# Transformer block with conditioned norms, 16-head attention and gated feed-forward

A Trainium2 kernel in Tile, and a series of changes to it. Each change is traced through the code, then its result is given.

The kernel normalises and modulates the tokens, projects queries, keys and values, runs softmax attention per unit `(b, hg, h)`, and then the output projection and a gated feed-forward. In the attention loop each step `k` makes one `prob` tile of `HG` heads by matmul and `AF.Exp`; `summed` adds the tiles into `accs[u]`, `weighted` multiplies them by the values, and the `normalize` functions divide one unit later. `InOrder` keeps the matmul, vector and scalar instructions in code order, while DMAs and `nc.gpsimd` work are ordered only by the tiles that they share and by slot waits. `later` puts calls on the queues `urgent` and `lazy`; `tick` traces one call, `flush` traces many, and `fresh` traces every queued call that holds the tile whose turn has come to be replaced. `Filler` spreads projection work over the loop and loads the next item when it starts the current one.

## The inputs

The reference program's inputs, by name, type and shape:

~~~text
x: float32 [4, 1024, 512]
cond_256: float32 [4, 128]
L0_cond_Wq: float32 [512, 512]
L0_cond_Wk: float32 [512, 512]
L0_cond_Wv: float32 [512, 512]
L0_cond_Wo: float32 [512, 512]
L0_cond_g1w: float32 [512, 128]
L0_cond_g1b: float32 [512]
L0_cond_b1w: float32 [512, 128]
L0_cond_b1b: float32 [512]
L0_cond_g2w: float32 [512, 128]
L0_cond_g2b: float32 [512]
L0_cond_b2w: float32 [512, 128]
L0_cond_b2b: float32 [512]
L0_cond_gate_w: float32 [2048, 512]
L0_cond_hid_w: float32 [2048, 512]
L0_cond_out_w: float32 [512, 2048]
~~~

## The kernel

This version passes the check below.

~~~python
import math
from collections import deque
from contextlib import ExitStack
import concourse.bass as bass
import concourse.tile as tile
from concourse import mybir
from concourse.masks import make_identity
from concourse._compat import with_exitstack
F32 = mybir.dt.float32
F32R = mybir.dt.float32r
I32 = mybir.dt.int32
AF = mybir.ActivationFunctionType
ALU = mybir.AluOpType
AX = mybir.AxisListType
PSUM = bass.MemoryType.PSUM
DRAM = bass.MemoryType.DRAM
P = 128
EPS = 1e-6
N_HEADS = 16
NB = 512
def raw(ap):
    return ap.bitcast(F32)
class InOrder:
    def __init__(self, tc, engine):
        self.tc, self.engine, self.before = tc, engine, None
    def __getattr__(self, name):
        call = getattr(self.engine, name)
        def ordered(*args, **kwargs):
            made = call(*args, **kwargs)
            ins = getattr(made, "ins", made)
            if self.before is not None:
                self.tc.add_manual_dep(
                    ins,
                    self.before,
                    mybir.DependencyInfo(mybir.DependencyClass.NoSync, mybir.DependencyReason.DATA),
                    reason="order",
                )
            self.before = ins.name
            return made
        return ordered
class Filler:
    def __init__(self):
        self.items, self.pieces, self.loaded = deque(), deque(), False
    def add(self, item):
        self.items.append(item)
    def left(self):
        return len(self.pieces) + sum(len(pieces) for _, pieces in self.items)
    def step(self):
        if not self.pieces:
            if not self.items:
                return
            load, pieces = self.items.popleft()
            if not self.loaded:
                load()
            self.pieces.extend(pieces)
            self.loaded = bool(self.items)
            if self.items:
                self.items[0][0]()
        self.pieces.popleft()()
@with_exitstack
def tile_cond_transformer_block(
    ctx: ExitStack,
    tc: tile.TileContext,
    x: bass.AP,
    cond_t: bass.AP,
    mod_w: bass.AP,
    mod_b: bass.AP,
    qk_w: bass.AP,
    vo_w: bass.AP,
    ffn_w: bass.AP,
    out: bass.AP,
):
    nc = tc.nc
    pe = InOrder(tc, nc.tensor)
    dve = InOrder(tc, nc.vector)
    act = InOrder(tc, nc.scalar)
    B, L, D = x.shape
    NF = ffn_w.shape[0]
    C = D // P
    DH = D // N_HEADS
    HG = P // DH
    T = L // P
    NH = L // NB
    TB = NB // P
    NT = B * T
    NBLK = NT // TB
    SCALE = 1.0 / math.sqrt(DH)
    KROWS = 3 * DH
    const = ctx.enter_context(tc.tile_pool(name="const", bufs=1))
    dram = ctx.enter_context(tc.tile_pool(name="dram", bufs=1, space=DRAM))
    keep = ctx.enter_context(tc.tile_pool(name="keep", bufs=2))
    ps = ctx.enter_context(tc.tile_pool(name="ps", bufs=2, space=PSUM))
    ident = const.tile([P, P], F32, tag="ident", name="ident")
    make_identity(nc, ident)
    ones = const.tile([P, DH], F32, tag="ones", name="ones")
    dve.memset(ones, 1.0)
    ssq1 = const.tile([P, NT], F32, tag="ssq1", name="ssq1")
    inv1 = const.tile([P, NT], F32, tag="inv1", name="inv1")
    def dram_tile(shape, name: str):
        return dram.tile(shape, F32, tag=name, name=name)
    x1_d = [dram_tile([P, D], f"x1d{t}") for t in range(NT)]
    ffn_d = [dram_tile([P, 2, 3 * D], f"ffnd{f}") for f in range(NF)]
    mod_d = [dram_tile([B, 2, D], f"modd{n}") for n in range(2)]
    def x_rows(ap: bass.AP, t: int):
        return ap[t // T, (t % T) * P : (t % T + 1) * P, :]
    urgent, lazy, count = [], [], {}
    def later(call, tiles, slow: bool = False):
        (lazy if slow else urgent).append((call, {id(t): t for t in tiles}))
    def run(queue, w):
        queue.remove(w)
        w[0]()
    def fresh(pool, shape, dtype, tag: str, name: str, bufs: int):
        tiles = count.setdefault(tag, [])
        if len(tiles) >= bufs:
            for queue in (urgent, lazy):
                for w in [w for w in queue if id(tiles[-bufs]) in w[1]]:
                    run(queue, w)
        tiles.append(pool.tile(shape, dtype, tag=tag, name=name, bufs=bufs))
        return tiles[-1]
    def bank(name: str, shape=(P, NB)):
        return fresh(ps, list(shape), F32, "w", name, 2)
    def tick():
        for queue in (urgent, lazy):
            if queue:
                run(queue, queue[0])
                return
    def flush(until=lambda: False):
        while (urgent or lazy) and not until():
            tick()
    def split(hi, lo, src):
        act.copy(hi, src)
        dve.tensor_tensor(lo, src, raw(hi), ALU.subtract)
    def inverse_rms(r, ssq, name: str):
        n = ssq.shape[1]
        v, w = (const.tile([P, NT], F32, tag=f"rs{k}", name=f"{name}_{k}")[:, :n] for k in range(2))
        dve.tensor_scalar(v, ssq, 1.0 / D, EPS, ALU.mult, ALU.add)
        half = w.bitcast(I32)
        dve.tensor_scalar(half, v.bitcast(I32), 1, None, ALU.logical_shift_right)
        dve.tensor_scalar(r.bitcast(I32), half, -1.0, float(0x5F3759DF), ALU.mult, ALU.add)
        for _ in range(4):
            dve.tensor_tensor(w, r, r, ALU.mult)
            dve.tensor_tensor(w, w, v, ALU.mult)
            dve.tensor_scalar(w, w, -0.5, 1.5, ALU.mult, ALU.add)
            dve.tensor_tensor(r, r, w, ALU.mult)
    def condition(sb, norm: int, b: int, name: str):
        gb = sb.tile([P, 2, D], F32, tag="gb", name=f"gb{name}", bufs=1)
        nc.sync.dma_start(
            out=gb.rearrange("p s d -> p (s d)"),
            in_=mod_d[norm][b : b + 1].rearrange("o s d -> o (s d)").to_broadcast([P, 2 * D]),
        )
        return gb
    def scaled(xt, inv, gb):
        dve.scalar_tensor_tensor(xt, xt, inv, gb[:, 0], ALU.mult, ALU.mult)
        nc.gpsimd.tensor_tensor(xt, xt, gb[:, 1], ALU.add)
    def turned(norm: int, t: int, xn, yh, yl, done: set):
        pt = bank(f"pn{norm}_{t}", (P, C, P))
        for c in range(C):
            pe.transpose(pt[:, c], xn[:, c * P : (c + 1) * P], ident)
        act.copy(yh, pt)
        def rest():
            dve.tensor_tensor(yl, pt, raw(yh), ALU.subtract)
            done.add((norm, t))
        later(rest, (pt,))
    def three(out_ap, wh, wl, mh, ml, first: bool, last: bool):
        pe.matmul(out_ap, wl, mh, start=first, stop=False)
        pe.matmul(out_ap, wh, ml, start=False, stop=False)
        pe.matmul(out_ap, wh, mh, start=False, stop=last)
    turned_t = set()
    def need(norm: int, block: int):
        flush(lambda: all((norm, block * TB + i) in turned_t for i in range(TB)))
    fill = Filler()
    def fill_step():
        tick()
        fill.step()
    phase = ExitStack()
    phase_ps = ExitStack()
    early = ExitStack()
    sb = phase.enter_context(tc.tile_pool(name="sb", bufs=2))
    pj = early.enter_context(tc.tile_pool(name="pj", bufs=2, side="right"))
    ps_st = phase_ps.enter_context(tc.tile_pool(name="ps_st", bufs=2, space=PSUM))
    ps_s = phase_ps.enter_context(tc.tile_pool(name="ps_s", bufs=3, space=PSUM))
    ps_av = phase_ps.enter_context(tc.tile_pool(name="ps_av", bufs=1, space=PSUM))
    EB = 3
    kst = [sb.tile([P, HG, L], F32R, tag=f"kst{i}", name=f"kst{i}", bufs=1) for i in range(2)]
    for k in kst:
        nc.gpsimd.memset(raw(k[KROWS : KROWS + 1]), 1.0)
    qk_d, o_d, v_d = {}, {}, {}
    for b in range(B):
        for h in range(NH):
            o_d[b, h] = dram_tile([P, C, 2, NB], f"od{b}_{h}")
            for hg in range(C):
                for which in range(2):
                    qk_d[b, hg, which, h] = dram_tile([2, DH, HG, NB], f"qkd{b}_{hg}_{which}_{h}")
        v_d[b] = dram_tile([P, T, D], f"vd{b}")
    wqk_d = {(i, hg): dram_tile([P, 2 * D], f"wqkd{i}_{hg}") for i in range(2) for hg in range(C)}
    made = set()
    stored = set()
    got = {}
    yT, gbs = {}, {}
    def item_norm(b: int, h: int):
        xt = []
        t0 = b * T + h * TB
        def load():
            for i in range(TB):
                xt.append(pj.tile([P, D], F32, tag="xt", name=f"xt{t0 + i}", bufs=TB))
                nc.sync.dma_start(out=xt[i], in_=x_rows(x, t0 + i))
            if h == 0 and b:
                gbs[b] = condition(pj, 0, b, f"1_{b}")
        def begin():
            if b == 0:
                for i in range(TB):
                    scr = fresh(sb, [P, D], F32, "stage", f"sq1_{t0 + i}", 2)
                    act.activation(scr, xt[i], AF.Square, accum_out=ssq1[:, t0 + i : t0 + i + 1])
                inverse_rms(inv1[:, t0 : t0 + TB], ssq1[:, t0 : t0 + TB], f"ir1_{h}")
            yT[b, h] = pj.tile([P, 2, C, NB], F32R, tag="yT", name=f"yT{b}_{h}", bufs=2)
            prepare(0)
            prepare(1)
        def prepare(i: int):
            scaled(xt[i], inv1[:, t0 + i : t0 + i + 1], gbs[b])
        def one(i: int):
            if i + 2 < TB:
                prepare(i + 2)
            cols = slice(i * P, (i + 1) * P)
            turned(0, t0 + i, xt[i], yT[b, h][:, 0, :, cols], yT[b, h][:, 1, :, cols], turned_t)
        return load, [begin] + [lambda i=i: one(i) for i in range(TB)]
    def item_qk(b: int, hg: int, which: int):
        wt, pp = [], {}
        def load():
            name = f"{b}_{hg}_{which}"
            wt.append(pj.tile([P, 2, C, P], F32R, tag="wqk", name=f"wqk{name}", bufs=2))
            flat = wt[0].rearrange("p s c m -> p (s c m)")
            if (which, hg) in made:
                nc.sync.dma_start(out=raw(flat), in_=wqk_d[which, hg])
            else:
                made.add((which, hg))
                st = fresh(sb, [P, D], F32, "stage", f"st{name}", 2)
                nc.sync.dma_start(out=st, in_=qk_w[which, hg])
                split(flat[:, :D], flat[:, D:], st)
                nc.sync.dma_start(out=wqk_d[which, hg], in_=raw(flat))
        def piece(h: int, c: int):
            if c == 0:
                pp[h] = bank(f"pqk{b}_{hg}_{which}_{h}")
            need(0, b * NH + h)
            w, y = wt[0], yT[b, h]
            three(pp[h], w[:, 0, c], w[:, 1, c], y[:, 0, c], y[:, 1, c], c == 0, c == C - 1)
            if c < C - 1:
                return
            e = fresh(sb, [P, 2, NB], F32R, "e", f"qke{b}_{hg}_{which}_{h}", EB)
            scale = 1.0 if which else SCALE
            act.mul(e[:, 0], pp[h], scale)
            def rest():
                dve.scalar_tensor_tensor(e[:, 1], pp[h], scale, raw(e[:, 0]), ALU.mult, ALU.subtract)
                for j in range(HG):
                    nc.sync.dma_start(
                        out=qk_d[b, hg, which, h][:, :, j, :].rearrange("s p n -> p s n"),
                        in_=raw(e[j * DH : (j + 1) * DH]),
                    )
                if h == NH - 1:
                    stored.add((b, hg, which))
            later(rest, (pp[h], e))
        return load, [lambda h=h, c=c: piece(h, c) for h in range(NH) for c in range(C)]
    def item_vo(i: int):
        st = {}
        def fetch(c: int):
            if c < C:
                st[c] = fresh(sb, [P, D], F32, "stage", f"stvo{i}_{c}", 2)
                nc.sync.dma_start(out=st[c], in_=vo_w[i, c])
        def load():
            got[i] = keep.tile([P, 2, C, D], F32R, tag="wvo", name=f"wvo{i}", bufs=1)
            fetch(0)
        def piece(c: int):
            fetch(c + 1)
            split(got[i][:, 0, c], got[i][:, 1, c], st[c])
        return load, [lambda c=c: piece(c) for c in range(C)]
    def item_v(b: int, t: int):
        pp = []
        def piece(c: int):
            if c == 0:
                pp.append(bank(f"pv{b}_{t}"))
            need(0, b * NH + t // TB)
            wt, y = got[0], yT[b, t // TB]
            cols = slice(t % TB * P, (t % TB + 1) * P)
            three(pp[0], y[:, 0, c, cols], y[:, 1, c, cols], wt[:, 0, c], wt[:, 1, c], c == 0, c == C - 1)
            if c == C - 1:
                ve = fresh(keep, [P, D], F32, "xo", f"ve{b}_{t}", 2)
                act.copy(ve, pp[0])
                nc.sync.dma_start(out=v_d[b][:, t, :], in_=ve)
                if t == T - 1:
                    stored.add((b, "v"))
        return lambda: None, [lambda c=c: piece(c) for c in range(C)]
    def item_out(b: int, t: int):
        o, r, pp = [], [], []
        def load():
            assert (b, t // TB, "o") in stored
            o.append(keep.tile([P, C, 2, P], F32R, tag="ot", name=f"ot{b}_{t}"))
            cols = slice(t % TB * P, (t % TB + 1) * P)
            nc.sync.dma_start(
                out=raw(o[0]).rearrange("p c s n -> p (c s) n"),
                in_=o_d[b, t // TB][:, :, :, cols].rearrange("p c s n -> p (c s) n"),
            )
            r.append(fresh(keep, [P, D], F32, "xo", f"xo{b}_{t}", 2))
            nc.sync.dma_start(out=r[0], in_=x_rows(x, b * T + t))
        def piece(c: int):
            if c == 0:
                pp.append(bank(f"po{b}_{t}"))
            wt = got[1]
            three(pp[0], o[0][:, c, 0], o[0][:, c, 1], wt[:, 0, c], wt[:, 1, c], c == 0, c == C - 1)
            if c == C - 1:
                def rest():
                    dve.tensor_tensor(r[0], pp[0], r[0], ALU.add)
                    nc.sync.dma_start(out=x1_d[b * T + t], in_=r[0])
                    stored.add((b, t, "x1"))
                later(rest, (pp[0], r[0]))
        return load, [lambda c=c: piece(c) for c in range(C)]
    def split_ffn(f: int, a: int):
        st = fresh(sb, [P, D], F32, "stage", f"fst{f}_{a}", 2)
        nc.sync.dma_start(out=st, in_=ffn_w[f, :, a * D : (a + 1) * D])
        e = fresh(sb, [P, 2, D], F32R, "e", f"fse{f}_{a}", EB)
        act.copy(e[:, 0], st)
        def rest():
            dve.tensor_tensor(e[:, 1], st, raw(e[:, 0]), ALU.subtract)
            nc.sync.dma_start(out=ffn_d[f][:, :, a * D : (a + 1) * D], in_=raw(e))
        later(rest, (st, e), True)
    def square(t: int):
        st = fresh(sb, [P, D], F32, "stage", f"xs{t}", 2)
        nc.sync.dma_start(out=st, in_=x_rows(x, t))
        act.activation(st, st, AF.Square, accum_out=ssq1[:, t : t + 1])
        if t == NT - 1:
            inverse_rms(inv1[:, T:], ssq1[:, T:], "ir1")
    units = [(b, hg, h) for b in range(B) for hg in range(C) for h in range(NH)]
    NU = len(units)
    qst, vt = {}, {}
    def load_k(b: int, hg: int):
        assert (b, hg, 1) in stored
        k = kst[(b * C + hg) % 2]
        for h in range(NH):
            cols = slice(h * NB, (h + 1) * NB)
            src = qk_d[b, hg, 1, h].rearrange("s p j n -> (s p) j n")
            nc.sync.dma_start(out=raw(k[0:DH, :, cols]), in_=src[0:DH])
            nc.sync.dma_start(out=raw(k[DH:KROWS, :, cols]), in_=src)
    def load_v(b: int, hg: int):
        assert (b, "v") in stored
        vt[b, hg] = sb.tile([P, T, P], F32, tag="vt", name=f"vt{b}_{hg}")
        nc.sync.dma_start(out=vt[b, hg], in_=v_d[b][:, :, hg * P : (hg + 1) * P])
    def load_q(u: int):
        b, hg, h = units[u]
        q = sb.tile([P, HG, NB], F32R, tag="qst", name=f"qst{u}", bufs=3)
        assert (b, hg, 0) in stored
        src = qk_d[b, hg, 0, h].rearrange("s p j n -> (s p) j n")
        nc.sync.dma_start(out=raw(q[0 : 2 * DH]), in_=src)
        nc.sync.dma_start(out=raw(q[2 * DH : KROWS]), in_=src[0:DH])
        qst[u] = q
    nmax = {}
    NM = HG * TB * NH
    LEAD = 2 * HG
    def max_pass(n: int):
        u, n = divmod(n, NM)
        if u >= NU:
            return
        b, hg, _ = units[u]
        if n == 0:
            nmax[u] = sb.tile([P, 2, HG * TB], F32, tag="nmax", name=f"nmax{u}")
        half, j, qt = n % NH, n // NH // TB, n // NH % TB
        s = ps_s.tile([P, NB], F32, tag="s", name=f"s{u}_{n}")
        pe.matmul(
            s,
            qst[u][0:KROWS, j, qt * P : (qt + 1) * P],
            kst[(b * C + hg) % 2][0:KROWS, j, half * NB : (half + 1) * NB],
            start=True,
            stop=True,
        )
        dve.tensor_reduce(nmax[u][:, half, n // NH : n // NH + 1], s, AX.X, ALU.max, negate=True)
        if n == NM - 1:
            nm = sb.tile([P, HG * TB], F32, tag="nm", name=f"nm{u}")
            dve.tensor_tensor(nm, nmax[u][:, 0], nmax[u][:, 1], ALU.min)
            nmax[u] = nm
    def max_rows(u: int):
        pm = bank(f"pm{u}", (P, P))
        pe.transpose(pm[0 : HG * TB], nmax[u], ident)
        row = sb.tile([HG * TB, P], F32R, tag="row", name=f"row{u}")
        act.copy(row, pm[0 : HG * TB])
        rm = dram_tile([1, HG * NB], f"rm{u}")
        nc.sync.dma_start(out=rm.rearrange("o (p n) -> (o p) n", n=P), in_=raw(row))
        nc.sync.dma_start(out=raw(qst[u][KROWS : KROWS + 1]).rearrange("o j n -> o (j n)"), in_=rm)
    probs, accs, avs, recs = {}, {}, {}, {}
    def weights(u: int, k: int, j: int):
        b, hg, _ = units[u]
        if j == 0:
            probs[u, k] = fresh(sb, [P, HG, NB], F32, "prob", f"prob{u}_{k}", 3)
        st = ps_st.tile([P, NB], F32, tag="st", name=f"st{u}_{k}_{j}")
        pe.matmul(
            st,
            kst[(b * C + hg) % 2][0 : KROWS + 1, j, k * P : (k + 1) * P],
            qst[u][0 : KROWS + 1, j, :],
            start=True,
            stop=True,
        )
        act.activation(probs[u, k][:, j], st, AF.Exp)
    summed_t = set()
    POOLED = {k: HG for k in range(T)} | {1: 3, 4: 3, 5: 3, 6: 3, 7: 2}
    def summed(u: int, k: int):
        p = probs[u, k]
        if k == 0:
            return
        if k == 1:
            accs[u] = sb.tile([P, HG, NB], F32, tag="acc", name=f"acc{u}", bufs=1)
        a = accs[u]
        n = POOLED[k]
        before = a if k > 1 else probs[u, 0]
        nc.gpsimd.tensor_tensor(a[:, :n], before[:, :n], p[:, :n], ALU.add)
        for j in range(n, HG):
            def add(j=j):
                dve.tensor_tensor(a[:, j], before[:, j], p[:, j], ALU.add)
                summed_t.add((u, k, j))
            later(add, (before, p), True)
    def weighted(u: int, k: int):
        b, hg, h = units[u]
        if k == 0:
            avs[u] = ps_av.tile([P, NB], F32, tag="av", name=f"av{u}")
        for j in range(HG):
            pe.matmul(
                avs[u][j * DH : (j + 1) * DH],
                vt[b, hg][:, k, j * DH : (j + 1) * DH],
                probs[u, k][:, j],
                start=(k == 0),
                stop=(k == T - 1),
            )
        if k == T - 1:
            a = fresh(sb, [P, NB], F32, "avs", f"avs{u}", 1)
            act.copy(a, avs[u])
            avs[u] = a
    def normalize_sums(u: int):
        flush(lambda: all((u, k, j) in summed_t for k in POOLED for j in range(POOLED[k], HG)))
        pp = bank(f"psum{u}")
        for j in range(HG):
            pe.matmul(pp[j * DH : (j + 1) * DH], ones, accs[u][:, j], start=True, stop=True)
        sums = sb.tile([P, NB], F32, tag="sums", name=f"sums{u}", bufs=1)
        act.copy(sums, pp)
        few = sb.tile([P, NB // DH], F32, tag="few", name=f"few{u}")
        sd = dram_tile([HG, NB], f"sd{u}")
        nc.sync.dma_start(out=sd, in_=sums[0:P:DH])
        nc.sync.dma_start(out=few, in_=sd.rearrange("j (p f) -> (j p) f", p=DH))
        recs[u] = few
    def normalize_inverse(u: int):
        few = recs[u]
        dve.reciprocal(few, few)
        rd = dram_tile([P, NB // DH], f"rd{u}")
        nc.sync.dma_start(out=rd, in_=few)
        recs[u] = fresh(sb, [P, NB], F32, "recb", f"recb{u}", 1)
        rows = rd.rearrange("(j p) f -> j (p f)", p=DH).unsqueeze(1).to_broadcast([HG, DH, NB])
        nc.sync.dma_start(out=recs[u], in_=rows)
    def normalize(u: int):
        b, hg, h = units[u]
        o, rec = avs[u], recs[u]
        def scale():
            dve.tensor_tensor(o, o, rec, ALU.mult)
            e = fresh(sb, [P, 2, NB], F32R, "e", f"oe{u}", EB)
            act.copy(e[:, 0], o)
            def rest():
                dve.tensor_tensor(e[:, 1], o, raw(e[:, 0]), ALU.subtract)
                nc.sync.dma_start(out=o_d[b, h][:, hg], in_=raw(e))
                if hg == C - 1:
                    stored.add((b, h, "o"))
            later(rest, (o, e), True)
        later(scale, (o, rec), True)
    fh, flo, y2T, acc, twice = {}, {}, {}, {}, {}
    pools = {}
    def load_hi(f: int):
        fh[f] = pools["early" if f < 2 else "late"].tile([P, 3, D], F32R, tag=f"fh{f}", name=f"fh{f}", bufs=1)
        nc.sync.dma_start(out=raw(fh[f]).rearrange("p a d -> p (a d)"), in_=ffn_d[f][:, 0])
    def load_lo(n: int, f: int):
        lo = pools["early"].tile([P, 2, D], F32R, tag="gl", name=f"gl{n}_{f}")
        nc.sync.dma_start(out=raw(lo).rearrange("p a d -> p (a d)"), in_=ffn_d[f][:, 1, : 2 * D])
        lo2 = pools["early"].tile([P, D], F32R, tag="ol", name=f"ol{n}_{f}")
        nc.sync.dma_start(out=raw(lo2), in_=ffn_d[f][:, 1, 2 * D :])
        flo[n, f] = lo, lo2
    def item_norm2(n: int):
        xt, got2 = [], {}
        t0 = n * TB
        def load():
            pool = pools["early"]
            for i in range(TB):
                xt.append(pool.tile([P, D], F32, tag="x1", name=f"x1_{t0 + i}", bufs=TB))
                assert (t0 // T, t0 % T + i, "x1") in stored
                nc.sync.dma_start(out=xt[i], in_=x1_d[t0 + i])
            got2["gb"] = condition(pool, 1, n * TB // T, f"2_{n}")
        def begin():
            pool = pools["early"]
            ssq = pool.tile([P, TB], F32, tag="ssq", name=f"ssq2_{n}")
            got2["inv"] = pool.tile([P, TB], F32, tag="inv", name=f"inv2_{n}")
            for i in range(TB):
                scr = pool.tile([P, D], F32, tag="scr", name=f"sq2_{t0 + i}", bufs=1)
                act.activation(scr, xt[i], AF.Square, accum_out=ssq[:, i : i + 1])
            inverse_rms(got2["inv"], ssq, f"ir2_{n}")
            where = pools["late" if n % 2 else "early"]
            y2T[n] = where.tile([P, 2, C, NB], F32R, tag="y2T", name=f"y2T{n}", bufs=1)
            prepare(0)
            prepare(1)
        def prepare(i: int):
            scaled(xt[i], got2["inv"][:, i : i + 1], got2["gb"])
        def one(i: int):
            if i + 2 < TB:
                prepare(i + 2)
            cols = slice(i * P, (i + 1) * P)
            turned(1, t0 + i, xt[i], y2T[n][:, 0, :, cols], y2T[n][:, 1, :, cols], turned_t)
        return load, [begin] + [lambda i=i: one(i) for i in range(TB)]
    def item_residual(n: int):
        x1t = []
        def load():
            for i in range(TB):
                t = n * TB + i
                x1t.append(pools["early"].tile([P, D], F32, tag="x1", name=f"xb{t}", bufs=TB))
                nc.sync.dma_start(out=x1t[i], in_=x1_d[t])
                twice[t] = pools["late"].tile([P, D], F32, tag="xr", name=f"xr{t}", bufs=TB)
                nc.sync.dma_start(out=twice[t], in_=x_rows(x, t))
        def add():
            for i in range(TB):
                r = twice[n * TB + i]
                nc.gpsimd.tensor_tensor(r, r, x1t[i], ALU.add)
        return load, [add]
    def hidden(n: int, f: int, h, e):
        parts = []
        need(1, n)
        y = y2T[n]
        lo = flo[n, f][0]
        for a in range(2):
            pp = ps_h.tile([P, NB], F32, tag="h", name=f"ph{n}_{f}_{a}")
            for c in range(C):
                cols = slice(c * P, (c + 1) * P)
                three(pp, fh[f][:, a, cols], lo[:, a, cols], y[:, 0, c], y[:, 1, c], c == 0, c == C - 1)
            parts.append(pp)
        gate, hid = parts
        act.activation(h, gate, AF.Sigmoid)
        dve.tensor_tensor(h, gate, h, ALU.mult)
        dve.tensor_tensor(h, hid, h, ALU.mult)
        act.copy(e[:, 0], h)
        nc.gpsimd.tensor_tensor(e[:, 1], h, raw(e[:, 0]), ALU.subtract)
        return e
    def accumulate(n: int, f: int, e):
        if f == 0:
            acc[n] = [ps_acc.tile([P, D], F32, tag=f"acc{i}", name=f"acc{n}_{i}") for i in range(TB)]
        lo = flo[n, f][1]
        for i in range(TB):
            cols = slice(i * P, (i + 1) * P)
            three(acc[n][i], e[:, 0, cols], e[:, 1, cols], fh[f][:, 2], lo, f == 0, f == NF - 1)
            if f == NF - 1:
                t = n * TB + i
                res = twice.pop(t)
                dve.tensor_tensor(res, acc[n][i], res, ALU.add)
                nc.sync.dma_start(out=x_rows(out, t), in_=res)
    def item_switch():
        def switch():
            early.close()
            pools["early"] = ctx.enter_context(
                tc.tile_pool(name="early", bufs=2, side="right", reuse_waits="tile")
            )
            for f in range(2):
                load_hi(f)
                load_lo(0, f)
        return lambda: None, [switch]
    def both(*calls):
        return lambda: [call() for call in calls]
    def second_norm(n, k, q):
        kq = k[1][:C] + q[1][:C]
        pieces = n[1][:1]
        for i in range(TB):
            pieces += kq[2 * i : 2 * i + 2] + [n[1][1 + i]]
        return pieces + k[1][C:] + q[1][C:]
    def item_next(b: int):
        k, q, n = item_qk(b, C - 1, 1), item_qk(b, C - 1, 0), item_norm(b + 1, 0)
        n2, k2, q2 = item_norm(b + 1, 1), item_qk(b + 1, 0, 1), item_qk(b + 1, 0, 0)
        kq = k[1][C:] + q[1][C:]
        pieces = [both(q[0], k[1][0])] + k[1][1:C] + q[1][:C] + n[1][:1] + kq[:C]
        for i in range(TB):
            pieces += [both(n[1][1 + i], k2[0]) if i == 0 else n[1][1 + i], kq[C + i]]
        then = second_norm(n2, k2, q2)
        pieces[-1] = both(n2[0], pieces[-1])
        return lambda: (k[0](), n[0]()), pieces + [both(q2[0], then[0])] + then[1:]
    condT = const.tile([P, B], F32, tag="condT", name="condT")
    nc.scalar.dma_start(out=condT, in_=cond_t)
    n0 = item_norm(0, 0)
    n1, k0, q0 = item_norm(0, 1), item_qk(0, 0, 1), item_qk(0, 0, 0)
    n0[0]()
    modw = sb.tile([P, 4, D], F32, tag="prob", name="modw", bufs=3)
    modb = sb.tile([P, 4, D], F32, tag="prob", name="modb", bufs=3)
    for n in range(2):
        cols = slice(2 * n, 2 * n + 2)
        flat = slice(2 * n * D, (2 * n + 2) * D)
        nc.scalar.dma_start(out=modw[:, cols].rearrange("p s d -> p (s d)"), in_=mod_w[:, flat])
        nc.scalar.dma_start(
            out=modb[:, cols].rearrange("p s d -> p (s d)"), in_=mod_b[:, flat].to_broadcast([P, 2 * D])
        )
    cond0 = const.tile([P, P], F32, tag="cond0", name="cond0")
    dve.tensor_copy(cond0, condT[:, 0:1].to_broadcast([P, P]))
    gbs[0] = pj.tile([P, 2, D], F32, tag="gb", name="gb1_0", bufs=1)
    for s in range(2):
        pm = bank(f"pgb{s}")
        pe.matmul(pm, cond0, modw[:, s], start=True, stop=True)
        dve.tensor_tensor(gbs[0][:, s], pm, modb[:, s], ALU.add)
    item_w = item_vo(0)
    for item in (k0, q0, n1):
        item[0]()
    def conditions():
        rows = sb.tile([B, 4, D], F32, tag="prob", name="modr", bufs=3)
        for s in range(4):
            pm = bank(f"pmod{s}")
            pe.matmul(pm[0:B], condT, modw[:, s], start=True, stop=True)
            dve.tensor_tensor(rows[:, s], pm[0:B], modb[0:B, s], ALU.add)
        for n in range(2):
            nc.sync.dma_start(out=mod_d[n], in_=rows[:, 2 * n : 2 * n + 2])
    item_w[0]()
    for call in n0[1] + second_norm(n1, k0, q0):
        tick()
        call()
    flush()
    load_k(0, 0)
    load_q(0)
    for call in item_w[1]:
        call()
    for t in range(T):
        fill.add(item_v(0, t))
    for which in (1, 0):
        fill.add(item_qk(0, 1, which))
    todo = fill.left()
    done = 0
    for n in range(NM):
        if n == 0:
            for _ in range(2 * C):
                fill_step()
                done += 1
        max_pass(n)
        while done < 2 * C + (n + 1) * (todo - 2 * C - 8) // NM:
            fill_step()
            done += 1
    load_q(1)
    max_rows(0)
    load_v(0, 0)
    while done < todo:
        fill_step()
        done += 1
    conditions()
    flush()
    for n in range(NM, NM + LEAD):
        max_pass(n)
    for b in range(B):
        if b:
            for t in range(T):
                fill.add(item_v(b, t))
            if b == B - 1:
                fill.add(item_vo(1))
        for hg in range(1 if b else 2, C - 1 if b < B - 1 else C):
            for which in (1, 0):
                fill.add(item_qk(b, hg, which))
        if b < B - 1:
            fill.add(item_next(b))
    fill.add(item_switch())
    for b in range(B - 1):
        for t in range(T):
            fill.add(item_out(b, t))
    fill.add(item_norm2(0))
    total = fill.left()
    spent = 0
    squares = deque(range(T, NT))
    chunks = deque((f, a) for f in range(NF) for a in range(3))
    for u, (b, hg, h) in enumerate(units):
        nxt = divmod(b * C + hg + 1, C)
        for k in range(T):
            step = u * T + k
            due = -(-(step + 1) * total // (NU * T))
            for j in range(HG):
                tick()
                weights(u, k, j)
                max_pass(step * HG + j + NM + LEAD)
                if j == 1:
                    if u and k == 0:
                        summed(u - 1, T - 1)
                    if u and k == 4:
                        normalize_inverse(u - 1)
                    if u and k == 6:
                        normalize(u - 1)
                    if k == 6 and u + 1 < NU:
                        max_rows(u + 1)
                    if k:
                        weighted(u, k - 1)
                    elif u:
                        weighted(u - 1, T - 1)
                elif spent < due:
                    fill.step()
                    spent += 1
                if u and (k, j) == (1, 3):
                    normalize_sums(u - 1)
                if j == 0 and k:
                    summed(u, k - 1)
                if j in (1, 3) and squares:
                    square(squares.popleft())
                if j == 1 and u >= 3 and chunks and k % 4 == 1:
                    split_ffn(*chunks.popleft())
            if k == 1 and h == 0 and nxt[0] < B:
                load_k(*nxt)
            if k == 2 and h == 1 and nxt[0] < B:
                load_v(*nxt)
            if k == 3 and u + 2 < NU:
                load_q(u + 2)
    summed(NU - 1, T - 1)
    flush()
    weighted(NU - 1, T - 1)
    phase_ps.close()
    ps_h = ctx.enter_context(tc.tile_pool(name="ps_h", bufs=2, space=PSUM, reuse_waits="tile"))
    ps_acc = ctx.enter_context(tc.tile_pool(name="ps_acc", bufs=1, space=PSUM, reuse_waits="tile"))
    def hidden_in(pool, th: str, te: str, n: int, f: int, bufs: int = 2):
        h = fresh(pool, [P, NB], F32, th, f"h{n}_{f}", 2)
        e = fresh(pool, [P, 2, NB], F32R, te, f"he{n}_{f}", bufs)
        return hidden(n, f, h, e)
    e0 = hidden_in(sb, "stage", "e", 0, 0, EB)
    normalize_sums(NU - 1)
    normalize_inverse(NU - 1)
    e1 = hidden_in(sb, "stage", "e", 0, 1, EB)
    accumulate(0, 0, e0)
    normalize(NU - 1)
    flush()
    accumulate(0, 1, e1)
    phase.close()
    pools["late"] = late = ctx.enter_context(tc.tile_pool(name="late", bufs=2, reuse_waits="tile"))
    before = None
    for t in range(T):
        fill.add(item_out(B - 1, t))
    for n in range(NBLK):
        if n + 1 < NBLK:
            fill.add(item_norm2(n + 1))
        fill.add(item_residual(n))
        start = 2 if n == 0 else 0
        for f in range(start, NF):
            if n == 0:
                load_hi(f)
            load_lo(n, f)
            e = hidden_in(late, "h", "he", n, f)
            if before is not None:
                accumulate(*before)
            before = (n, f, e)
            tick()
            for _ in range(-(-fill.left() // max(NF - 2 - f, 1))):
                fill_step()
    accumulate(*before)
def kernel(**inputs):
    import numpy as np
    import concourse.bacc as bacc
    from concourse.bass_utils import run_bass_kernel_spmd
    given = {k.removeprefix("L0_cond_"): np.asarray(a) for k, a in inputs.items()}
    x = given["x"]
    D = x.shape[2]
    C = D // P
    NF = given["gate_w"].shape[0] // P
    norms = ("g1", "b1", "g2", "b2")
    def blocks(w, n):
        return w.reshape(n, P, C, P).transpose(0, 3, 2, 1).reshape(n, P, D)
    arrays = {
        "x": x,
        "cond_t": given["cond_256"].T,
        "mod_w": np.concatenate([given[f"{n}w"].T for n in norms], axis=1),
        "mod_b": np.concatenate([given[f"{n}b"] for n in norms])[None],
        "qk_w": np.stack([blocks(given[w], C) for w in ("Wq", "Wk")]),
        "vo_w": np.stack([given[w].T.reshape(C, P, D) for w in ("Wv", "Wo")]),
        "ffn_w": np.concatenate(
            [
                blocks(given["gate_w"], NF),
                blocks(given["hid_w"], NF),
                given["out_w"].reshape(D, NF, P).transpose(1, 2, 0),
            ],
            axis=2,
        ),
    }
    arrays = {f"in_{k}": np.ascontiguousarray(a) for k, a in arrays.items()}
    nc = bacc.Bacc("TRN2", target_bir_lowering=False, num_devices=1)
    args = [
        nc.dram_tensor(k, a.shape, mybir.dt.from_np(a.dtype), kind="ExternalInput").ap() for k, a in arrays.items()
    ]
    args.append(nc.dram_tensor("out", x.shape, F32, kind="ExternalOutput").ap())
    with tile.TileContext(nc, schedule_with_timeline_sim=True) as tc:
        tile_cond_transformer_block(tc, *args)
    return run_bass_kernel_spmd(nc, [arrays], core_ids=[0]).results[0]["out"]
~~~

## The check

Each version is built for the chip and then run in the instruction-level simulator with its race detector on. The run must end, and the outputs must be finite and agree with the reference within bounds. A version can fail by a data race (a PSUM bank conflict among them), a semaphore race, a deadlock, NaN or inf, wrong values, a read of memory that it has not written, or a refusal by the build. The simulator fills memory that was never written with NaN and refuses most reads of bytes that still belong to an earlier tile. Tile gives a tile its slot at its first write; tiles of one tag take their slots in the order in which the code first writes them, while other ready work may be reordered; a deadlock over slots is found when the kernel is built.

## Change 1, to the kernel above

~~~diff
--- before.py
+++ after.py
@@ -397,7 +397,7 @@
         )
         act.activation(probs[u, k][:, j], st, AF.Exp)
     summed_t = set()
-    POOLED = {k: HG for k in range(T)} | {1: 3, 4: 3, 5: 3, 6: 3, 7: 2}
+    POOLED = {k: HG for k in range(T)} | {4: 3, 5: 3, 6: 3, 7: 2}
     def summed(u: int, k: int):
         p = probs[u, k]
         if k == 0:
@@ -406,13 +406,12 @@
             accs[u] = sb.tile([P, HG, NB], F32, tag="acc", name=f"acc{u}", bufs=1)
         a = accs[u]
         n = POOLED[k]
-        before = a if k > 1 else probs[u, 0]
-        nc.gpsimd.tensor_tensor(a[:, :n], before[:, :n], p[:, :n], ALU.add)
+        nc.gpsimd.tensor_tensor(a[:, :n], (a if k > 1 else probs[u, 0])[:, :n], p[:, :n], ALU.add)
         for j in range(n, HG):
             def add(j=j):
-                dve.tensor_tensor(a[:, j], before[:, j], p[:, j], ALU.add)
+                dve.tensor_tensor(a[:, j], a[:, j], p[:, j], ALU.add)
                 summed_t.add((u, k, j))
-            later(add, (before, p), True)
+            later(add, (p,), True)
     def weighted(u: int, k: int):
         b, hg, h = units[u]
         if k == 0:
@@ -438,7 +437,8 @@
         act.copy(sums, pp)
         few = sb.tile([P, NB // DH], F32, tag="few", name=f"few{u}")
         sd = dram_tile([HG, NB], f"sd{u}")
-        nc.sync.dma_start(out=sd, in_=sums[0:P:DH])
+        for j in range(HG):
+            nc.sync.dma_start(out=sd[j : j + 1], in_=sums[j * DH : j * DH + 1])
         nc.sync.dma_start(out=few, in_=sd.rearrange("j (p f) -> (j p) f", p=DH))
         recs[u] = few
     def normalize_inverse(u: int):
~~~

The change moves the whole `k == 1` sum to `nc.gpsimd`, makes the deferred `add` read `a[:, j]` and hold only `p`, and stores `sums` to `sd` with one DMA per head. Two things are to be checked: whether every column of `accs[u]` is written before a deferred `add` reads it, and whether the `HG` DMAs fill `sd` with the rows that `sums[0:P:DH]` selected.

`POOLED[1]` is now `HG`, which is 4, so at `k == 1` the `nc.gpsimd.tensor_tensor` line writes all four columns of `accs[u]` from `probs[u, 0]` and `probs[u, 1]`. Deferred adds exist for `k` 4, 5 and 6 (column 3) and for 7 (columns 2 and 3), all queued by later calls of `summed`. Each therefore reads a column that already has a traced write. An `acc` tile comes from `sb.tile`, so `fresh` never searched for it; holding `p` still forces the add before the `prob` tile three later. `normalize_sums` waits for all five triples.

With `DH` 32, `sums[0:P:DH]` selects partitions 0, 32, 64 and 96. The loop sends partition `j * DH` to `sd[j : j + 1]`, the same four rows of 512 values, each stored once. The load of `few` reads all of `sd`. The Trainium skill's page "DMA: Bandwidth & Descriptors" says that a shared queue does not order two DMAs; here `sd` is a tracked tile, so the load waits for all four stores.

Verdict: it passes the check.

Result: the version passed the check.

## Change 2, on top of change 1

~~~diff
--- before.py
+++ after.py
@@ -397,7 +397,7 @@
         )
         act.activation(probs[u, k][:, j], st, AF.Exp)
     summed_t = set()
-    POOLED = {k: HG for k in range(T)} | {4: 3, 5: 3, 6: 3, 7: 2}
+    POOLED = {k: HG for k in range(T)} | {1: 3, 4: 3, 5: 3, 6: 3, 7: 2}
     def summed(u: int, k: int):
         p = probs[u, k]
         if k == 0:
~~~

The change sets `POOLED[1]` to 3, so that at `k == 1` the last column of `accs[u]` goes to the deferred `add` and not to `nc.gpsimd`. Two things are to be checked: whether `a[:, 3]` already holds column 3 of `probs[u, 0]` when that `add` reads it, and whether that `add` is traced before the `nc.gpsimd` sum at `k == 2` reads the column.

With `n` equal to 3, the `nc.gpsimd` line at `k == 1` writes `a[:, :3]`. The deferred call is `dve.tensor_tensor(a[:, j], a[:, j], p[:, j], ALU.add)` with `j` equal to 3. The tile `a` was made by `sb.tile` in the same call of `summed`, and no line has written its column 3. Column 3 of `probs[u, 0]` enters no sum at all.

The add is queued at step `k == 2`, `j == 0`. In unit 0 `lazy` holds nothing else, since `split_ffn` needs `u >= 3` and `normalize` needs an earlier unit, and `urgent` holds no more than one entry. The `tick()` calls at `j` 1 and 2 therefore trace the add, before `summed(0, 2)` runs at `k == 3`. The order holds, but the first instruction to touch column 3 of unit 0's `acc` tile, the first of its tag, is a read of 512 unwritten values per partition. On a chip the column would start from stale bytes and the fourth head's denominator would lack 128 keys.

Verdict: it reads memory that it has not written, or goes out of bounds.

Result: the version read memory that it had not written, or went out of bounds.

~~~text
RuntimeError: Attempt to read data for sbuf tensor acc0_994 (id: 88) accessed memory that's uninitialized
~~~

## Change 3, to the kernel above

~~~diff
--- before.py
+++ after.py
@@ -397,22 +397,20 @@
         )
         act.activation(probs[u, k][:, j], st, AF.Exp)
     summed_t = set()
-    POOLED = {k: HG for k in range(T)} | {1: 3, 4: 3, 5: 3, 6: 3, 7: 2}
     def summed(u: int, k: int):
-        p = probs[u, k]
-        if k == 0:
-            return
         if k == 1:
             accs[u] = sb.tile([P, HG, NB], F32, tag="acc", name=f"acc{u}", bufs=1)
-        a = accs[u]
-        n = POOLED[k]
-        before = a if k > 1 else probs[u, 0]
-        nc.gpsimd.tensor_tensor(a[:, :n], before[:, :n], p[:, :n], ALU.add)
-        for j in range(n, HG):
-            def add(j=j):
-                dve.tensor_tensor(a[:, j], before[:, j], p[:, j], ALU.add)
-                summed_t.add((u, k, j))
-            later(add, (before, p), True)
+            nc.gpsimd.tensor_tensor(accs[u], probs[u, 0], probs[u, 1], ALU.add)
+        elif k > 1:
+            if k < T - 1:
+                nc.gpsimd.tensor_tensor(accs[u], accs[u], probs[u, k], ALU.add)
+                return
+            for j in range(HG):
+                a = accs[u][:, j]
+                def add(a=a, j=j):
+                    dve.tensor_tensor(a, a, probs[u, k][:, j], ALU.add)
+                    summed_t.add((u, j))
+                later(add, (probs[u, k],), True)
     def weighted(u: int, k: int):
         b, hg, h = units[u]
         if k == 0:
@@ -430,7 +428,7 @@
             act.copy(a, avs[u])
             avs[u] = a
     def normalize_sums(u: int):
-        flush(lambda: all((u, k, j) in summed_t for k in POOLED for j in range(POOLED[k], HG)))
+        flush(lambda: all((u, j) in summed_t for j in range(HG)))
         pp = bank(f"psum{u}")
         for j in range(HG):
             pe.matmul(pp[j * DH : (j + 1) * DH], ones, accs[u][:, j], start=True, stop=True)
~~~

The change removes `POOLED`, sums `probs` on `nc.gpsimd` up to `T - 2`, and leaves all `HG` columns of the last step to deferred `dve` adds. Two things are to be checked: whether `flush` in `normalize_sums` has all four adds traced before the matmuls read `accs[u]`, and whether each `probs[u, k]` is read by its sum before a later `prob` tile takes its slot.

`summed(u - 1, T - 1)` runs at `k == 0`, `j == 1` of unit `u` and queues four adds, one per column. Each puts its `(u, j)` into `summed_t` only when it is traced, and no other step adds pairs. `normalize_sums(u - 1)` comes at `k` 1, `j` 3, and its `flush` keeps calling `tick` until all four pairs are there, so the matmuls are traced after the adds and depend on them through `accs`. The `nc.gpsimd` sums for `k` 1 to 6 were traced in the previous unit, so every add reads a written column. The last unit gets `summed(NU - 1, T - 1)` and a full `flush()`.

The tag `prob` has three slots, so `probs[u, k]` gives way to the tile three steps later. `summed(u, k)` runs at step `k + 1`, two steps before that. `probs[u, 0]` is read at step 2 and replaced at step 3. `probs[u, T - 1]` is replaced at step 2 of the next unit, after `normalize_sums` at step 1 has traced the four adds that read it.

Verdict: it passes the check.

Result: the version passed the check.

## Change 4, on top of change 1

~~~diff
--- before.py
+++ after.py
@@ -447,8 +447,11 @@
         rd = dram_tile([P, NB // DH], f"rd{u}")
         nc.sync.dma_start(out=rd, in_=few)
         recs[u] = fresh(sb, [P, NB], F32, "recb", f"recb{u}", 1)
-        rows = rd.rearrange("(j p) f -> j (p f)", p=DH).unsqueeze(1).to_broadcast([HG, DH, NB])
-        nc.sync.dma_start(out=recs[u], in_=rows)
+        for j in range(HG):
+            nc.sync.dma_start(
+                out=recs[u][j * DH : (j + 1) * DH],
+                in_=rd[j * DH : (j + 1) * DH].rearrange("(o p) f -> o (p f)", o=1).to_broadcast([DH, NB]),
+            )
     def normalize(u: int):
         b, hg, h = units[u]
         o, rec = avs[u], recs[u]
~~~

The change fills `recs[u]` with `HG` DMAs, each broadcasting one head's rows of `rd` over `DH` partitions, in place of one broadcast DMA. Two things are to be checked: whether each rearranged slice of `rd` gives its head's `NB` reciprocals in query order, and whether the four DMAs together write all of `recs[u]` that `scale` in `normalize` reads.

`few` is loaded through `"j (p f) -> (j p) f"` with `p` 32 and `f` 16, so its partition `j * 32 + p` holds queries `p * 16` to `p * 16 + 15` of head `j`, and `rd` has the same layout. The slice `rd[j * DH : (j + 1) * DH]` is the 32 rows of head `j`; `"(o p) f -> o (p f)"` with `o=1` makes them one row whose element `p * 16 + f` belongs to that query. This is 512 reciprocals in query order, and `to_broadcast([DH, NB])` repeats them on 32 partitions.

The four destinations are partitions 0–31, 32–63, 64–95 and 96–127, each with all `NB` columns, so all 128 partitions are written once. `weighted` puts head `j` in `avs[u][j * DH : (j + 1) * DH]`, the same partitions. `scale` is queued by `normalize` at `k == 6`, after the DMAs at `k == 4`, and reads `rec` as one tile, so it waits for all four. The tag `recb` has one slot; `fresh` traces the previous unit's `scale`, if it is still queued, before the new tile is made.

Verdict: it passes the check.

Result: the version passed the check.

## Change 5, on top of change 4

~~~diff
--- before.py
+++ after.py
@@ -397,7 +397,7 @@
         )
         act.activation(probs[u, k][:, j], st, AF.Exp)
     summed_t = set()
-    POOLED = {k: HG for k in range(T)} | {4: 3, 5: 3, 6: 3, 7: 2}
+    POOLED = {k: HG for k in range(T)} | {1: 3, 4: 3, 5: 3, 6: 3, 7: 2}
     def summed(u: int, k: int):
         p = probs[u, k]
         if k == 0:
@@ -406,12 +406,13 @@
             accs[u] = sb.tile([P, HG, NB], F32, tag="acc", name=f"acc{u}", bufs=1)
         a = accs[u]
         n = POOLED[k]
-        nc.gpsimd.tensor_tensor(a[:, :n], (a if k > 1 else probs[u, 0])[:, :n], p[:, :n], ALU.add)
+        before = a if k > 1 else probs[u, 0]
+        nc.gpsimd.tensor_tensor(a[:, :n], before[:, :n], p[:, :n], ALU.add)
         for j in range(n, HG):
             def add(j=j):
-                dve.tensor_tensor(a[:, j], a[:, j], p[:, j], ALU.add)
+                dve.tensor_tensor(a[:, j], before[:, j], p[:, j], ALU.add)
                 summed_t.add((u, k, j))
-            later(add, (p,), True)
+            later(add, (before, p), True)
     def weighted(u: int, k: int):
         b, hg, h = units[u]
         if k == 0:
~~~

The change gives column 3 of the `k == 1` sum back to the deferred `add`, which now reads `before` and is queued with both `before` and `p`. Two things are to be checked: whether that `add` is traced before the `nc.gpsimd` sum at `k == 2` reads `a[:, 3]`, and whether `probs[u, 0]` keeps its `prob` slot until the `add` has read it.

`summed(u, 1)` runs at step `k == 2`, `j == 0`; `nc.gpsimd` writes columns 0 to 2, and the add for column 3 is queued with `before`, which is `probs[u, 0]`, and with `p`. At step `k == 3`, `j == 0`, `weights` calls `fresh` for the next `prob` tile. With `bufs` 3 its `tiles[-bufs]` is `probs[u, 0]`, so an add that is still queued is traced there. `summed(u, 2)`, whose `nc.gpsimd` line reads all four columns, comes later in the same `j == 0` pass. Its read of `a[:, 3]` thus follows a traced write, and the shared tile makes it wait.

The add now computes `before[:, j] + p[:, j]`, so it reads no unwritten column of `a`. `fresh` traces it before `pool.tile` makes `probs[u, 3]`, and the slot of `probs[u, 0]` is released only when this read is done too. For `k` 4 to 7 `before` is `a`, whose four columns are then written, and `normalize_sums` waits for all six triples, `(u, 1, 3)` included.

Verdict: it passes the check.

Result: the version passed the check.

## Change 6, on top of change 3

~~~diff
--- before.py
+++ after.py
@@ -436,7 +436,8 @@
         act.copy(sums, pp)
         few = sb.tile([P, NB // DH], F32, tag="few", name=f"few{u}")
         sd = dram_tile([HG, NB], f"sd{u}")
-        nc.sync.dma_start(out=sd, in_=sums[0:P:DH])
+        for j in range(HG):
+            nc.sync.dma_start(out=sd[j : j + 1], in_=sums[j * DH : j * DH + 1])
         nc.sync.dma_start(out=few, in_=sd.rearrange("j (p f) -> (j p) f", p=DH))
         recs[u] = few
     def normalize_inverse(u: int):
@@ -445,8 +446,11 @@
         rd = dram_tile([P, NB // DH], f"rd{u}")
         nc.sync.dma_start(out=rd, in_=few)
         recs[u] = fresh(sb, [P, NB], F32, "recb", f"recb{u}", 1)
-        rows = rd.rearrange("(j p) f -> j (p f)", p=DH).unsqueeze(1).to_broadcast([HG, DH, NB])
-        nc.sync.dma_start(out=recs[u], in_=rows)
+        for j in range(HG):
+            nc.sync.dma_start(
+                out=recs[u][j * DH : (j + 1) * DH],
+                in_=rd[j * DH : (j + 1) * DH].rearrange("(o p) f -> o (p f)", o=1).to_broadcast([DH, NB]),
+            )
     def normalize(u: int):
         b, hg, h = units[u]
         o, rec = avs[u], recs[u]
@@ -672,6 +676,8 @@
                 if j == 1:
                     if u and k == 0:
                         summed(u - 1, T - 1)
+                    if u and k == 2:
+                        normalize_sums(u - 1)
                     if u and k == 4:
                         normalize_inverse(u - 1)
                     if u and k == 6:
@@ -685,9 +691,7 @@
                 elif spent < due:
                     fill.step()
                     spent += 1
-                if u and (k, j) == (1, 3):
-                    normalize_sums(u - 1)
-                if j == 0 and k:
+                if j == 2 and k:
                     summed(u, k - 1)
                 if j in (1, 3) and squares:
                     square(squares.popleft())
~~~

The change splits the `sd` and `recs[u]` DMAs by head, moves `normalize_sums(u - 1)` to `k == 2`, `j == 1`, and moves `summed(u, k - 1)` to `j == 2`. Two things are to be checked: whether the matmuls on `accs[u - 1]` are traced before `accs[u]` takes the single `acc` slot, and whether each `prob` tile is summed before its slot is reused.

In step `k == 2` of unit `u`, `normalize_sums(u - 1)` runs in the pass `j == 1`, and `summed(u, 1)`, which makes and first writes `accs[u]`, runs in the pass `j == 2`. The four adds of the previous unit were queued at `k == 0`, and `fresh` at `k == 2`, `j == 0` traces any still queued, before the matmuls. So every read of `accs[u - 1]` is traced before the write that needs the one `acc` slot, and that write waits for nothing that follows it. `normalize_inverse(u - 1)` at `k == 4` still finds `few`, filled from the four rows 0, 32, 64 and 96 of `sums`; the four broadcasts cover all 128 partitions of `recs`.

For `k` from 1 to `T - 2`, `probs[u, k]` is summed at step `k + 1`, `j == 2`, and multiplied at `j == 1` of the same step; the tile that replaces it is made at step `k + 3`, `j == 0`. `probs[u, 0]` is read at step 2 and replaced at step 3. `probs[u, T - 1]` is replaced at step 2 of the next unit, where `fresh` traces any of its adds still queued first.

Verdict: it passes the check.

Result: the version passed the check.
